# Rebalancing work between GpSimd, VectorE and ScalarE around the end of the memory stage and the dispatch stage

A Trainium2 kernel in raw Bass, reviewed for correctness before it was run.

## The reference

~~~python
import numpy as np
import jax
import jax.numpy as jnp
def _softmax(x, axis=-1):
    return jax.nn.softmax(x, axis=axis)
def _gelu(x):
    return jax.nn.gelu(x, approximate=True)
def _silu(x):
    return jax.nn.silu(x)
def _sigmoid(x):
    return jax.nn.sigmoid(x)
def _layernorm(x, axis=-1, eps=1e-05):
    m = jnp.mean(x, axis=axis, keepdims=True)
    v = jnp.var(x, axis=axis, keepdims=True)
    return (x - m) / jnp.sqrt(v + eps)
def _scatter_add(tgt, idx, src, axis=0):
    return tgt.at[idx].add(src)
def _segment_sum(src, seg, n):
    return jax.ops.segment_sum(src, seg, n)
kernel_name = 'mk_seq_postln_d1_jaxref_r8_d7ed37'
def setup_inputs(seed: int=0):
    np.random.seed(seed)
    _w = jnp.asarray
    def _L0_attn_setup():
        import jax, jax.numpy as jnp
        from jax import lax
        import numpy as np
        D_MODEL = 128
        K = 32
        K_Q = 4
        N_ANCHOR = 4
        N_DECAY = K - N_ANCHOR
        M = 8
        KS = 4
        H = D_MODEL // K
        N_REP = K // K_Q
        DIM_K = D_MODEL
        DIM_DECAY = K
        DIM_Q = K_Q * H * M * 2
        TOTAL = DIM_K + DIM_DECAY + DIM_Q
        B, L = (2, 256)
        key = jax.random.key(seed)
        ks = jax.random.split(key, 8)
        x = jax.random.normal(ks[0], (B, L, D_MODEL), jnp.float32)
        W_in = jax.random.normal(ks[1], (D_MODEL, TOTAL), jnp.float32) * D_MODEL ** (-0.5)
        conv_k = jax.random.normal(ks[2], (KS, 1, DIM_K + DIM_DECAY), jnp.float32) * 0.3
        grid = np.linspace(-np.pi / 3, np.pi / 3, M)
        theta = jnp.asarray(np.tile(grid.reshape(1, 1, 1, 1, M), (1, 1, K, H, 1)), jnp.float32)
        decay_slopes = jnp.log(jnp.exp(jnp.asarray(np.geomspace(0.001, 0.1, N_DECAY), jnp.float32)) - 1.0)
        anchor_slopes = jnp.log(jnp.exp(jnp.asarray(np.geomspace(0.01, 0.1, N_ANCHOR), jnp.float32)) - 1.0)
        score_scale = jnp.ones((K,), jnp.float32)
        lim = float(np.sqrt(6.0 / (H + H)))
        W_re = jax.random.uniform(ks[3], (H, H), jnp.float32, -lim, lim)
        W_im = jax.random.uniform(ks[4], (H, H), jnp.float32, -lim, lim)
        norm_scale = jnp.ones((2 * H,), jnp.float32)
        W_out = jax.random.normal(ks[5], (D_MODEL, D_MODEL), jnp.float32) * D_MODEL ** (-0.5)
        return dict(x=x, W_in=W_in, conv_k=conv_k, theta=theta, decay_slopes=decay_slopes, anchor_slopes=anchor_slopes, score_scale=score_scale, W_re=W_re, W_im=W_im, norm_scale=norm_scale, W_out=W_out)
    _L0_attn_in = _L0_attn_setup()
    def _L0_ffn_setup():
        import jax, jax.numpy as jnp
        import numpy as np
        TOP_K = 2
        def _mlp(x, w_fc, w_proj):
            return jnp.square(jax.nn.relu(x @ w_fc.T)) @ w_proj.T
        key = jax.random.key(seed)
        ks = jax.random.split(key, 6)
        B, S, D, E = (4, 256, 128, 8)
        d_ff = 4 * D
        x = jax.random.normal(ks[0], (B, S, D), dtype=jnp.float32)
        router_w = jax.random.normal(ks[1], (E, D), dtype=jnp.float32) * 0.02
        w_fc = jax.random.normal(ks[2], (E, d_ff, D), dtype=jnp.float32) * 0.02
        w_proj = jax.random.normal(ks[3], (E, D, d_ff), dtype=jnp.float32) * 0.02
        shared_fc = jax.random.normal(ks[4], (d_ff, D), dtype=jnp.float32) * 0.02
        shared_proj = jax.random.normal(ks[5], (D, d_ff), dtype=jnp.float32) * 0.02
        return {'x': x, 'router_w': router_w, 'w_fc': w_fc, 'w_proj': w_proj, 'shared_fc': shared_fc, 'shared_proj': shared_proj}
    _L0_ffn_in = _L0_ffn_setup()
    _d = {'L0_attn_x': _L0_attn_in['x'], 'L0_attn_W_in': _L0_attn_in['W_in'], 'L0_attn_conv_k': _L0_attn_in['conv_k'], 'L0_attn_theta': _L0_attn_in['theta'], 'L0_attn_decay_slopes': _L0_attn_in['decay_slopes'], 'L0_attn_anchor_slopes': _L0_attn_in['anchor_slopes'], 'L0_attn_score_scale': _L0_attn_in['score_scale'], 'L0_attn_W_re': _L0_attn_in['W_re'], 'L0_attn_W_im': _L0_attn_in['W_im'], 'L0_attn_norm_scale': _L0_attn_in['norm_scale'], 'L0_attn_W_out': _L0_attn_in['W_out'], 'L0_ffn_router_w': _L0_ffn_in['router_w'], 'L0_ffn_w_fc': _L0_ffn_in['w_fc'], 'L0_ffn_w_proj': _L0_ffn_in['w_proj'], 'L0_ffn_shared_fc': _L0_ffn_in['shared_fc'], 'L0_ffn_shared_proj': _L0_ffn_in['shared_proj']}
    _x0 = _d['L0_attn_x']
    _d['L0_attn_x'] = jax.random.normal(jax.random.fold_in(jax.random.key(seed), 1), (4, 1024, 128), dtype=_x0.dtype)
    del _x0
    return _d
def reference(L0_attn_x, L0_attn_W_in, L0_attn_conv_k, L0_attn_theta, L0_attn_decay_slopes, L0_attn_anchor_slopes, L0_attn_score_scale, L0_attn_W_re, L0_attn_W_im, L0_attn_norm_scale, L0_attn_W_out, L0_ffn_router_w, L0_ffn_w_fc, L0_ffn_w_proj, L0_ffn_shared_fc, L0_ffn_shared_proj):
    def _L0_attn_ref(x, W_in, conv_k, theta, decay_slopes, anchor_slopes, score_scale, W_re, W_im, norm_scale, W_out):
        import jax, jax.numpy as jnp
        from jax import lax
        import numpy as np
        D_MODEL = 128
        K = 32
        K_Q = 4
        N_ANCHOR = 4
        N_DECAY = K - N_ANCHOR
        M = 8
        KS = 4
        H = D_MODEL // K
        N_REP = K // K_Q
        DIM_K = D_MODEL
        DIM_DECAY = K
        DIM_Q = K_Q * H * M * 2
        TOTAL = DIM_K + DIM_DECAY + DIM_Q
        B, L = (2, 256)
        b, l, _ = x.shape
        z = x @ W_in
        z_mem = z[..., :DIM_K + DIM_DECAY]
        q_raw = z[..., DIM_K + DIM_DECAY:]
        zp = jnp.pad(z_mem, ((0, 0), (KS - 1, 0), (0, 0)))
        z_mem = lax.conv_general_dilated(zp, conv_k, window_strides=(1,), padding='VALID', dimension_numbers=('NWC', 'WIO', 'NWC'), feature_group_count=DIM_K + DIM_DECAY)
        k_val = z_mem[..., :DIM_K].reshape(b, l, K, H)
        s_raw = z_mem[..., -K:].reshape(b, l, K, 1)
        q = q_raw.reshape(b, l, K_Q, H, M, 2)
        q_re, q_im = (q[..., 0], q[..., 1])
        pos = jnp.arange(l, dtype=jnp.float32)
        slopes_d = jax.nn.softplus(decay_slopes).reshape(1, 1, N_DECAY, 1)
        dist = jnp.maximum(jnp.float32(l - 1) - pos, 0.0)
        lw_d = -slopes_d * dist[None, :, None, None]
        slopes_a = jax.nn.softplus(anchor_slopes).reshape(1, 1, N_ANCHOR, 1)
        lw_a = -slopes_a * pos[None, :, None, None]
        log_tw = jnp.concatenate([lw_d, lw_a], axis=2)
        log_p = jnp.clip(score_scale[None, None, :, None] * s_raw, -20.0, 20.0)
        p_w = jnp.exp(log_p + log_tw)
        phi = k_val[..., None] * theta
        re_k = jnp.cos(phi)
        im_k = jnp.sin(phi)
        den = jnp.cumsum(p_w[..., 0], axis=1)
        pwb = p_w[..., None]
        num_re = jnp.cumsum(pwb * re_k, axis=1)
        num_im = jnp.cumsum(pwb * im_k, axis=1)
        inv = lax.rsqrt(jnp.maximum(den, 0.0001))
        inv = (inv * inv)[..., None, None]
        s_re = (num_re * inv).reshape(b, l, K_Q, N_REP, H, M)
        s_im = (num_im * inv).reshape(b, l, K_Q, N_REP, H, M)
        qr = q_re.reshape(b, l, K_Q, 1, H, M)
        qi = q_im.reshape(b, l, K_Q, 1, H, M)
        out_re = jnp.sum(s_re * qr + s_im * qi, axis=-1).reshape(b, l, K, H)
        out_im = jnp.sum(s_im * qr - s_re * qi, axis=-1).reshape(b, l, K, H)
        y_re = out_re * norm_scale[:H] * jnp.diagonal(W_re)
        y_im = out_im * norm_scale[H:] * jnp.diagonal(W_im)
        y = jax.nn.silu((y_re + y_im).reshape(b, l, DIM_K))
        return y @ W_out
    def _L0_ffn_ref(x, router_w, w_fc, w_proj, shared_fc, shared_proj):
        import jax, jax.numpy as jnp
        import numpy as np
        TOP_K = 2
        def _mlp(x, w_fc, w_proj):
            return jnp.square(jax.nn.relu(x @ w_fc.T)) @ w_proj.T
        B, S, D = x.shape
        E = router_w.shape[0]
        T = B * S
        flat = x.reshape(T, D)
        logits = flat @ router_w.T
        probs = jax.nn.softmax(logits.astype(jnp.float32), axis=-1)
        topk_p, topk_i = jax.lax.top_k(probs, TOP_K)
        topk_w = (topk_p / jnp.maximum(topk_p.sum(-1, keepdims=True), 1e-09)).astype(flat.dtype)
        combine = jnp.zeros((T, E), dtype=flat.dtype)
        combine = combine.at[jnp.arange(T)[:, None], topk_i].add(topk_w)
        out = jnp.zeros_like(flat)
        for e in range(E):
            out = out + _mlp(flat, w_fc[e], w_proj[e]) * combine[:, e:e + 1]
        out = out + _mlp(flat, shared_fc, shared_proj)
        return out.reshape(B, S, D)
    x = L0_attn_x
    x = _layernorm(x + _L0_attn_ref(x, L0_attn_W_in, L0_attn_conv_k, L0_attn_theta, L0_attn_decay_slopes, L0_attn_anchor_slopes, L0_attn_score_scale, L0_attn_W_re, L0_attn_W_im, L0_attn_norm_scale, L0_attn_W_out), axis=-1)
    x = _layernorm(x + _L0_ffn_ref(x, L0_ffn_router_w, L0_ffn_w_fc, L0_ffn_w_proj, L0_ffn_shared_fc, L0_ffn_shared_proj), axis=-1)
    return x
_drawn_inputs = setup_inputs
def setup_inputs(seed=0):
    import zlib
    import numpy as np
    out = dict(_drawn_inputs(seed))
    spreads = {'L0_attn_score_scale': (1.0, 0.6), 'L0_attn_norm_scale': (1.0, 0.2)}
    factors = {'L0_attn_anchor_slopes': 35.712,
     'L0_ffn_router_w': 3.247,
     'L0_ffn_w_fc': 3.095,
     'L0_ffn_w_proj': 2.816}
    for name, (base, spread) in spreads.items():
        noise = np.random.default_rng([zlib.crc32(name.encode()), seed]).standard_normal(out[name].shape)
        drawn = base * np.exp(spread * noise) if base else spread * noise
        out[name] = jnp.asarray(drawn.astype(out[name].dtype))
    for name, factor in factors.items():
        out[name] = (out[name] * factor).astype(out[name].dtype)
    return out
~~~

## The kernel before

This version passed the check below.

Parts that the change does not touch are left out, as marked.

~~~python
from collections import namedtuple
from contextlib import ExitStack
import concourse.bass as bass
from concourse import mybir
ALU = mybir.AluOpType
ACT = mybir.ActivationFunctionType
AX = mybir.AxisListType
F32 = mybir.dt.float32
F32R = mybir.dt.float32r
I32 = mybir.dt.int32
U32 = mybir.dt.uint32
P = 128
D = 128
B, L = 4, 1024
TPB = L // P
NT = B * TPB
K, H, M, KQ = 32, 4, 8, 4
REP = K // KQ
KH = K * H
HM = H * M
NF = KH * M
TAPS = 4
HALO = TAPS - 1
E, FF = 8, 512
FC = FF // P
NE = E + 1
GT = 4
BLANK = 4
KG = 64
GK = KH // KG
U = 4
NG = NT // GT
NTOK = B * L
SG = NG // 2
NCONST = 22 + GK * M + KG + TAPS * KH
ROWS = 256
FULL = -(-(2 * NTOK - E * (ROWS - 1)) // ROWS)
HALF = (2 * NTOK - FULL * ROWS + E * (P - 1)) // P
TILES = FULL + HALF
REGION = NTOK
TABLE = E * REGION + E * ROWS
RW = D + 2
XR = 3
NOWHERE = 1 << 20
ROUND = 12582912.0
TURN = 6.283185
HALF_PI = 1.5707963267948966
EPS = 1e-5
WARMING = 5
ROOT_SEED = 0x5F375A00
POWERS = (0, 1, 2, 4, 6)
STEPS = 3
MemoryStage = namedtuple("MemoryStage", "sync background scalar gpsimd tensor vector y_done y_last frac_done k_kept q_kept "
                         "prod_done later_in x_tok_in table_set fills")
DispatchStage = namedtuple("DispatchStage", "sync scalar gpsimd tensor vector sent tabled experts_in")
RoutedStage = namedtuple("RoutedStage", "sync scalar gpsimd tensor vector scattered x_kept rel_done banks kept")
FinishStage = namedtuple("FinishStage", "sync scalar tensor vector")
def build(nc, x, x_T, w_mem, w_query, consts, dist, tabs, W_out, router_T, w_up, w_down, out):
    with ExitStack() as c:
        def sb(name, shape, dt=F32):
            return c.enter_context(nc.sbuf_tensor(name, shape, dt))
        x_tok = sb("x_tok", [P, NT, D])
        y_all = sb("y_all", [P, NT, KH])
# ... lines 64 to 74 left out
        table = nc.dram_tensor("table_scratch", (TABLE, RW), F32, kind="Internal").ap()
        pick_dram = nc.dram_tensor("pick_scratch", (2 * NTOK, D), F32, kind="Internal").ap()
        with ExitStack() as once:
            used_once = Setup(nc, once)
        early = Early(nc, c)
        mem = memory(nc, c, used_once, x_T, w_mem, w_query, consts, dist, tabs, W_out, router_T, x,
                     x_tok, y_all, ident, tri, rows, w_out, routerT, table)
        dis = dispatch(nc, c, early, mem, x_tok, y_all, ident, tri, rows, w_out, routerT, w_up, w_down, w1, w2,
                       expert, start, table)
        rou = routed(nc, c, dis, ident, w1, w2, expert, start, table, pick_dram)
# ... lines 85 to 99 left out
        @block.gpsimd
        def _(pool):
            tail, rest = dis.gpsimd(pool)
            mem.gpsimd(pool, tail)
# ... lines 104 to 119 left out
class Setup:
    def __init__(self, nc, c):
        def sb(name, shape, dt=F32):
            return c.enter_context(nc.sbuf_tensor("setup_" + name, shape, dt))
        QK = KQ * HM
# ... lines 125 to 136 left out
class Early:
    def __init__(self, nc, c):
        def sb(name, shape, dt=F32):
            return c.enter_context(nc.sbuf_tensor("dispatch_" + name, shape, dt))
        MOST = REGION // ROWS
# ... lines 142 to 178 left out
def memory(nc, outer, once, x_T, w_mem, w_query, consts_d, dist_d, tabs, W_out, router_T, x,
           x_tok, y_all, ident, tri, rows, w_out, routerT, table):
    with ExitStack() as c:
        def sb(name, shape, dt=F32):
            return c.enter_context(nc.sbuf_tensor("memory_" + name, shape, dt))
        def ps(name, shape):
            return c.enter_context(nc.psum_tensor("memory_" + name, shape, F32))
        def sem(name):
            return outer.enter_context(nc.semaphore("memory_" + name))
# ... lines 188 to 190 left out
        QK = KQ * HM
# ... lines 192 to 247 left out
        ph_done = sem("ph_done")
        rnd_done = sem("rnd_done")
        frac_done = sem("frac_done")
        abs_done = sem("abs_done")
        feat_done = sem("feat_done")
        wfeat_done = sem("wfeat_done")
        carry_due = sem("carry_due")
        carried = [sem(f"carried{b}") for b in range(B)]
        sum_done = sem("sum_done")
        prod_done = sem("prod_done")
        rows_kept = sem("rows_kept")
        red_done = sem("red_done")
        y_done = sem("y_done")
        y_last = sem("y_last")
        warmed = sem("warmed")
        blanked = sem("blanked")
        table_set = sem("table_set")
        HL = L // 2
        FILLS = TABLE // (P * BLANK)
        FIRST_FILL = 11
        CHUNKS = ((0, 256), (256, 512), (512, 1024))
        pq_v = pq[:].rearrange("p u c -> p (u c)")
        PART = CHUNKS[0][1]
        PARTS = L // PART
        z_at = [nsum[:, n * 512:n * 512 + HALO + PART] for n in range(PARTS)]
        p_at = (nsum[:, 0:256], pq_v[:, 0:256], pq_v)
        INVERT = {4: 0, 8: 1, 12: 2, 16: 3, 20: 4, 24: 5}
# ... lines 275 to 279 left out
        def sync(s):
# ... lines 281 to 290 left out
            s.dma_start(dist[:, CHUNKS[0][1]:], dist_d[:, CHUNKS[0][1]:]).then_inc(dist_in[1], 16)
            s.dma_start(rows[:], tabs[:, 2 * P:]).then_inc(later_in, 16)
            s.dma_start(w_out[:], W_out).then_inc(later_in, 16)
            s.dma_start(routerT[:], router_T).then_inc(later_in, 16)
        def background(s, weights):
            s.wait_ge(blanked, 1)
# ... lines 297 to 311 left out
        def scalar(act, tail):
# ... lines 313 to 332 left out
            def rounding(i):
                act.wait_ge(ph_done, i + 1)
                if i >= U:
                    act.wait_ge(sum_done, 2 * (i - U) + 2)
                nc.scalar.activation(feat[:, i % U, 0], ph[:], ACT.Copy, bias=ROUND).then_inc(rnd_done, 1)
            def fold(i):
                act.wait_ge(frac_done, i + 1)
                nc.scalar.activation(feat[:, i % U, 1], feat[:, i % U, 0], ACT.Abs).then_inc(abs_done, 1)
            def sine(i):
                nc.scalar.activation(feat[:, i % U, 0], feat[:, i % U, 0], ACT.Sin, scale=TURN).then_inc(feat_done, 1)
            def cosine(i):
                act.wait_ge(abs_done, i + 1)
                nc.scalar.activation(feat[:, i % U, 1], feat[:, i % U, 1], ACT.Sin, scale=-TURN, bias=half_pi[:]
                                     ).then_inc(feat_done, 1)
            def last_row(i, h):
                b = i % B
                act.wait_ge(prod_done, 2 * i + 1 + h)
                if i >= B:
                    act.wait_ge(carried[b], 16 * (i // B))
# ... lines 352 to 395 left out
        def gpsimd(pool, tail):
            n = [0]
            def link(ins):
                n[0] += 1
                ins.then_inc(pchain, 1)
                pool.wait_ge(pchain, n[0])
            pool.wait_ge(consts_in, 16)
            pool.wait_ge(th_scaled, 1)
            nc.gpsimd.tensor_tensor(th_f[:].rearrange("p g (k m) -> p g k m", m=M),
                                    band.unsqueeze(1).unsqueeze(3).broadcast_to([P, GK, KG, M]),
                                    theta4[:].unsqueeze(2).broadcast_to([P, GK, KG, M]), ALU.mult
                                    ).then_inc(th_made, 1)
            ex, zt, z2, acc = sp[:, 1:2], sp[:, 3:4], sp[:, 4:5], sp[:, 5:6]
            pool.wait_ge(soft_inv, 1)
            link(nc.gpsimd.tensor_tensor(zt, z2, ex, ALU.mult))
            link(nc.gpsimd.tensor_tensor(z2, zt, zt, ALU.mult))
# ... lines 412 to 415 left out
            nc.gpsimd.tensor_scalar(sp[:, 7:8], acc, sp[:, 6:7], -1.0, ALU.add, ALU.mult).then_inc(soft_done, 1)
            pool.wait_ge(coef_done, 1)
            pool.wait_ge(wq_in, 16)
            def by_h(v):
                return v.unsqueeze(1).unsqueeze(3).broadcast_to([P, KQ, H, M])
# ... lines 421 to 428 left out
            def weigh(i):
                j, b = i // B, i % B
                pool.wait_ge(p_kept, 1 if j < 2 else 2 if j < 4 else 3)
                pv = p_tok[:, j, b, :].unsqueeze(2).broadcast_to([P, K, HM])
                for h in range(2):
                    pool.wait_ge(feat_done, 2 * i + 1 + h)
                    v = feat[:, i % U, h].rearrange("p (k c) -> p k c", k=K)
                    nc.gpsimd.tensor_tensor(v, v, pv, ALU.mult).then_inc(wfeat_done, 1)
            def carry(i):
                b = i % B
                pool.wait_ge(wfeat_done, 2 * i + 2)
                pool.wait_ge(rows_kept, 2 * (i - B) + 2)
                nc.gpsimd.sem_inc(carry_due, 1)
                pool.dma_start(feat[0:1, i % U].rearrange("p h c -> p (h c)"), last_rows[32 * b + 31:32 * b + 32, :],
                               accum_op=ALU.add).then_inc(carried[b], 16)
            def scale(j):
                pool.wait_ge(red_done, GT * (j + 1))
                pool.wait_ge(inverted, j + 1)
                nc.gpsimd.tensor_tensor(
                    y_all[:, GT * j:GT * j + GT, :].rearrange("p b (k h) -> p b k h", h=H),
                    y_raw[:, j % 2].rearrange("p b (k h) -> p b k h", h=H),
                    inv_den[:, j].unsqueeze(3).broadcast_to([P, B, K, H]), ALU.mult).then_inc(y_done, 1)
            for i in range(NT):
                weigh(i)
                if i >= B:
                    carry(i)
                tail(i)
                if i % B == 3 and B < i < NT - 1:
                    scale(i // B - 1)
        def tensor(pe, tail):
            def scores(n):
                pe.wait_ge(x_in[min(n, 2)], 16)
                for b in range(B):
                    last = nc.tensor.matmul(z_at[n][b * K:(b + 1) * K], w_in[:, KH:KH + K],
                                            xT[:, b, n * PART:(n + 1) * PART + HALO], start=True, stop=True)
                last.then_inc(z_done, 1)
            def value(j, t):
                if t == 0:
                    pe.wait_ge(x_in[0 if j < 2 else 1 if j < 4 else 2], 16)
                    pe.wait_ge(k_kept, j + 1)
                ins = nc.tensor.matmul(pk[:], wconv[:, t, :], xT[:, :, j * P + t:j * P + t + P],
# ... lines 470 to 499 left out
            def queries(n):
# ... lines 501 to 504 left out
                elif n in (3, 6):
                    pe.wait_ge(den_kept, n // 3)
                pe.wait_ge(x_in[0 if n < 4 else 1 if n < 8 else 2], 16)
                for u in range(2):
                    j, b = (2 * n + u) // B, (2 * n + u) % B
# ... lines 510 to 525 left out
            def sums(i, halves=(0, 1)):
# ... lines 527 to 529 left out
                for h in halves:
                    pe.wait_ge(wfeat_done, 2 * i + 1 + h)
                    if i:
                        pe.wait_ge(prod_done, 2 * i - 1 + h)
                        if i <= NT - B:
                            pe.wait_ge(rows_kept, 2 * i - 1 + h)
# ... lines 536 to 583 left out
        def vector(dve, tail):
# ... lines 585 to 594 left out
            n[0] = 1
            nc.vector.memset(blank[:, :, D:D + 1].bitcast(U32), NOWHERE).then_inc(blanked, 1)
            dve.wait_ge(consts_in, 16)
            dve.wait_ge(w_arrived, 16)
# ... lines 599 to 605 left out
            link(nc.vector.tensor_tensor(coef[:].rearrange("p i h -> p (i h)"), norm8, diag8, ALU.mult))
            nc.vector.tensor_scalar(ncoef[:], coef[:], -1.0, None, ALU.mult).then_inc(coef_done, 1)
            dve.wait_ge(soft_exp, 1)
            link(nc.vector.tensor_scalar(sp[:, 3:4], sp[:, 1:2], 2.0, None, ALU.add))
# ... lines 610 to 630 left out
            def denominators(h):
# ... lines 632 to 635 left out
                nc.vector.tensor_tensor_scan(den[:, cols], one_row[:], pT[:, cols],
                                             den[:, HL - 1:HL] if h else 0.0, ALU.mult, ALU.add).then_inc(den_done, 1)
            def keep_den(h):
                dve.wait_ge(den_turned, h + 1)
                nc.vector.tensor_scalar(inv_den[:, 4 * h:4 * h + 4].rearrange("p j b k -> p (j b k)"), pq_v, 1e-4,
                                        None, ALU.max).then_inc(den_kept, 1)
            def invert(j):
                dve.wait_ge(den_kept, 1 + j // 4)
# ... lines 644 to 648 left out
            def fraction(i):
                dve.wait_ge(rnd_done, i + 1)
                v = feat[:, i % U, 0]
                nc.vector.scalar_tensor_tensor(v, v, -ROUND, ph[:], ALU.add, ALU.subtract).then_inc(frac_done, 1)
            def products(i):
                return prod if i <= NT - B else feat[:, (i - 1) % U]
            def read_out(i, halves=(0, 1)):
                j, b = i // B, i % B
                if b % 2 == 0:
                    dve.wait_ge(q_kept, i // 2 + 1)
                if 0 < i <= NT - B:
                    dve.wait_ge(red_done, i)
                for h in halves:
                    dve.wait_ge(sum_done, 2 * i + 1 + h)
                    nv = nsum[:, h * NF:(h + 1) * NF].rearrange("p (q r c) -> p q r c", q=KQ, r=REP)
                    qv = query[:, (i // 2) % 2, i % 2, h * QK:(h + 1) * QK].rearrange("p (q c) -> p q c", q=KQ)
                    nc.vector.tensor_tensor(products(i)[:, h, :].rearrange("p (q r c) -> p q r c", q=KQ, r=REP),
                                            nv, qv.unsqueeze(2).broadcast_to([P, KQ, REP, HM]), ALU.mult
                                            ).then_inc(prod_done, 1)
            def reduce(i):
                j, b = i // B, i % B
                dve.wait_ge(prod_done, 2 * i + 2)
                if b == 0 and j >= 2:
                    dve.wait_ge(y_done, j - 1)
                nc.vector.tensor_reduce(y_raw[:, j % 2, b, :], products(i)[:, 0:2].rearrange("p h (c m) -> p c h m", m=M),
                                        AX.XY, ALU.add).then_inc(red_done, 1)
            def scale_last(j):
                dve.wait_ge(red_done, GT * (j + 1))
                dve.wait_ge(inverted, j + 1)
                nc.vector.tensor_tensor(
                    y_all[:, GT * j:GT * j + GT, :].rearrange("p b (k h) -> p b k h", h=H),
                    y_raw[:, j % 2].rearrange("p b (k h) -> p b k h", h=H),
                    inv_den[:, j].unsqueeze(3).broadcast_to([P, B, K, H]), ALU.mult).then_inc(y_last, 1)
            filtered(0)
            fraction(0)
            decayed(0)
            filtered(1)
            decayed(1)
# ... lines 687 to 691 left out
            for i in range(NT):
                j, b = i // B, i % B
                if b % 2 == 0 and 0 < i < NT - 2:
                    q_part(i // 2)
                if i == 0:
# ... lines 697 to 700 left out
                if i + 3 < NT:
                    fraction(i + 3)
                read_out(i, (0, 1) if i else (1,))
                if i in (4, 10):
                    keep_den(i // 10)
                if i < NT - B:
                    reduce(i)
                elif i == NT - B + 1:
                    reduce(i - 1)
                if i == 0:
                    decayed(2)
                if i in INVERT:
                    invert(INVERT[i])
                if i == NT - 4:
                    q_part(NT // 2 - 1)
                tail(i)
            return reduce, invert, scale_last
        return MemoryStage(sync=sync, background=background, scalar=scalar, gpsimd=gpsimd, tensor=tensor, vector=vector,
                           y_done=y_done, y_last=y_last, frac_done=frac_done, k_kept=k_kept, q_kept=q_kept, prod_done=prod_done,
                           later_in=later_in, x_tok_in=x_tok_in, table_set=table_set, fills=FILLS)
def dispatch(nc, outer, early, mem, x_tok, y_all, ident, tri, rows, w_out, routerT, w_up, w_down, w1, w2,
             expert, start, table):
    MOST = REGION // ROWS
    LAST_REDUCES = {0: NT - 3, 1: NT - 2, 2: NT - 1}
    with ExitStack() as c:
        def sb(name, shape, dt=F32):
            return outer.enter_context(nc.sbuf_tensor("dispatch_" + name, shape, dt))
        def ps(name):
            return c.enter_context(nc.psum_tensor("dispatch_" + name, [P, GT * P], F32))
        def sem(name):
            return outer.enter_context(nc.semaphore("dispatch_" + name))
        xrow, x1T, syT, res, stats, mv = early.xrow, early.x1T, early.syT, early.res, early.stats, early.mv
        var, minus_half, root, newton = early.var, early.minus_half, early.root, early.newton
        off, lg, best, which, gap = early.off, early.lg, early.best, early.which, early.gap
        ratio, hot, sel, part, seen, base = early.ratio, early.hot, early.sel, early.part, early.seen, early.base
        hit, spot, slot, steps, fills = early.hit, early.spot, early.slot, early.steps, early.fills
# ... lines 737 to 743 left out
        pa = ps("pa")
        pb = ps("pb")
        sph = [ps(f"sph{i}") for i in range(2)]
        spo = ps("spo")
        ps("unused")
        px = ps("px")
        plr = ps("plr")
        pl, pr = plr[:, 0:GT * E], plr[:, GT * E:2 * GT * E + E]
        shared_in = sem("shared_in")
        experts_in = sem("experts_in")
        chain = sem("chain")
        ones_set = sem("ones_set")
        silu_done = sem("silu_done")
        yT_done = sem("yT_done")
        yT_kept = sem("yT_kept")
        proj_done = sem("proj_done")
        var_done = sem("var_done")
        root_done = sem("root_done")
        x1_done = sem("x1_done")
        row_done = sem("row_done")
        xT_done = sem("xT_done")
        xT_kept = sem("xT_kept")
        log_done = sem("log_done")
        log_kept = sem("log_kept")
        gap_done = sem("gap_done")
# ... lines 769 to 782 left out
        iota8 = rows[:, 0:E]
        token = rows[:, P:P + NT]
        def group(g):
            return slice(g * GT, (g + 1) * GT)
# ... lines 787 to 790 left out
        def tensor(pe):
            def turn_y(g):
# ... lines 793 to 795 left out
                else:
                    pe.wait_ge(mem.frac_done, NT)
                for t in range(GT):
                    last = nc.tensor.transpose(pa[:, t * P:(t + 1) * P], y_all[:, g * GT + t, :], ident[:])
                last.then_inc(yT_done, 1)
            def project(g):
# ... lines 802 to 804 left out
                else:
                    pe.wait_ge(mem.later_in, 48)
                for t in range(GT):
                    last = nc.tensor.matmul(pb[:, t * D:(t + 1) * D], syT[:, g % 2, t * P:(t + 1) * P], w_out[:],
                                            start=True, stop=True)
                last.then_inc(proj_done, 1)
            def turn_x(g):
# ... lines 812 to 814 left out
                else:
                    pe.wait_ge(mem.k_kept, TPB + 1)
                for t in range(GT):
                    last = nc.tensor.transpose(px[:, t * P:(t + 1) * P], xrow[:, 0, g * GT + t, 0:D], ident[:])
                last.then_inc(xT_done, 1)
            def route(g):
# ... lines 821 to 823 left out
                else:
                    pe.wait_ge(mem.q_kept, NT // 2)
                for t in range(GT):
                    last = nc.tensor.matmul(pl[:, t * E:(t + 1) * E], x1T[:, g % XR, t, :], routerT[:],
# ... lines 828 to 845 left out
            def up(g, q):
# ... lines 847 to 849 left out
                if n == 0:
                    pe.wait_ge(shared_in, 32)
                    pe.wait_ge(mem.prod_done, 2 * NT)
                nc.tensor.matmul(sph[q % 2][:], w1[:, E, q * P:(q + 1) * P],
                                 x1T[:, g % XR].rearrange("p t c -> p (t c)"), start=True, stop=True
# ... lines 855 to 917 left out
        def scalar(act):
            def silu(g):
                if g < TPB - 2:
                    act.wait_ge(mem.y_done, g + 1)
                else:
                    act.wait_ge(mem.y_last, g - (TPB - 2) + 1)
                v = y_all[:, group(g), :]
                nc.scalar.activation(v, v, ACT.Silu).then_inc(silu_done, 1)
# ... lines 926 to 930 left out
            def second_row(g):
                act.wait_ge(x1_done, g + 1)
                nc.scalar.copy(xrow[:, 1, group(g), 0:D], xrow[:, 0, group(g), 0:D]).then_inc(row_done, 1)
            def keep_x(g):
                act.wait_ge(xT_done, g + 1)
# ... lines 936 to 957 left out
            def tail(i):
# ... lines 959 to 962 left out
                if i == NT - 3:
                    for g in range(2, NG - 2):
                        silu(g)
                    nc.scalar.copy(tri_r[:], tri[:])
                    nc.scalar.activation(ones_r[:], tri[:], ACT.Copy, bias=1.0, scale=0.0).then_inc(ones_set, 1)
                    keep_y(1)
            def rest():
# ... lines 970 to 974 left out
                for g in range(NG):
# ... lines 976 to 978 left out
                    square(g, 0)
                    if 0 < g < NG - 1:
                        second_row(g + 1)
                    relu(g, 1)
                    if g == 0:
                        keep_x(1)
                    square(g, 1)
                    if g == 0:
                        second_row(1)
                    if 0 < g < NG - 1:
                        slope(g + 1)
                        weigh(g + 1)
                    relu(g, 2)
                    square(g, 2)
                    if g == 0:
                        slope(1)
                        weigh(1)
                    relu(g, 3)
                    square(g, 3)
                    if g in (2, 3):
                        silu(g + 4)
                    if g + 3 < NG:
                        keep_y(g + 3)
            return tail, rest
        def gpsimd(pool):
            def inverse_root(g):
                pool.wait_ge(var_done, g + 1)
                nc.gpsimd.tensor_tensor(root[:], var[:], minus_half[:], ALU.pow).then_inc(root_done, 1)
            def scatter(g):
                pool.wait_ge(row_done, g + 1)
                pool.wait_ge(weight_done, g + 1)
                pool.wait_ge(slot_done, g + 1)
                if g == 0:
                    pool.wait_ge(mem.table_set, 16 * mem.fills)
                for n in range(g * GT, (g + 1) * GT):
                    for r in range(2):
                        if n == g * GT + 2 and r == 1 and g + 2 in POWERS:
                            inverse_root(g + 2)
                        nc.gpsimd.indirect_dma_start(
                            out=table, in_=xrow[:, r, n, :], in_offset=None,
                            out_offset=bass.IndirectOffsetOnAxis(ap=slot[:, r, n:n + 1], axis=0)
                        ).then_inc(sent[r], 16)
            def tail(i):
                if i >= NT - 2:
                    inverse_root(i - (NT - 2))
            def rest():
                for g in range(NG):
                    scatter(g)
            return tail, rest
        def vector(dve):
            cnt = [0]
            def link(ins):
                cnt[0] += 1
                ins.then_inc(chain, 1)
                dve.wait_ge(chain, cnt[0])
            def constants():
                dve.wait_ge(mem.later_in, 48)
                nc.vector.memset(minus_half[:], -0.5)
                nc.vector.tensor_scalar(seen[:].rearrange("p s e -> p (s e)"), rows[:, 0:2 * E], 0.0, None, ALU.mult
                                        ).then_inc(seen_done, 1)
                nc.vector.tensor_scalar(off[:], iota8, float(REGION), -1.0, ALU.mult, ALU.add)
                nc.vector.tensor_scalar(steps[:, 0], rows[:, 0:MOST], float(ROWS), float(ROWS), ALU.mult, ALU.add)
                nc.vector.tensor_scalar(steps[:, 1], rows[:, 0:MOST], float(P), None, ALU.mult)
                nc.vector.memset(one8[:], 1.0)
                link(nc.vector.memset(used[:], 0.0))
            def tokens():
                for r in range(2):
                    last = nc.vector.tensor_scalar(xrow[:, r, :, D:D + 1].bitcast(U32), token.unsqueeze(2),
                                                   float(r * NTOK), None, ALU.add)
                link(last)
            def residual(g):
                dve.wait_ge(proj_done, g + 1)
                if g:
                    dve.wait_ge(x1_done, g)
                else:
                    dve.wait_ge(mem.x_tok_in, 16 * B)
                link(nc.vector.tensor_tensor(res[:].rearrange("p t c -> p (t c)"), pb[:],
                                             x_tok[:, group(g), :].rearrange("p t c -> p (t c)"), ALU.add))
                for t in range(GT):
                    last = nc.vector.bn_stats(stats[:, t, :], res[:, t, :])
                link(last)
                for t in range(GT):
                    last = nc.vector.bn_aggr(mv[:, t, :], stats[:, t, :])
                link(last)
                nc.vector.tensor_scalar(var[:], mv[:, :, 1], EPS, None, ALU.add).then_inc(var_done, 1)
            def normalise(g):
                dve.wait_ge(var_done, g + 1)
                if g in POWERS:
                    dve.wait_ge(root_done, POWERS.index(g) + 1)
                else:
                    link(nc.vector.tensor_scalar(bits[:], var[:].bitcast(I32), 1, None, ALU.logical_shift_right))
                    link(nc.vector.tensor_scalar(root[:].bitcast(I32), bits[:], -1.0, float(ROOT_SEED), ALU.mult, ALU.add))
                for n in range(1 if g in POWERS else STEPS):
                    link(nc.vector.tensor_tensor(newton[:, 0], var[:], root[:], ALU.mult))
                    link(nc.vector.scalar_tensor_tensor(newton[:, 1], newton[:, 0], -0.5, root[:], ALU.mult, ALU.mult))
                    link(nc.vector.scalar_tensor_tensor(root[:], newton[:, 1], 1.5, root[:], ALU.add, ALU.mult))
                for t in range(GT):
                    last = nc.vector.tensor_scalar(xrow[:, 0, g * GT + t, 0:D], res[:, t, :], mv[:, t, 0:1],
                                                   root[:, t:t + 1], ALU.subtract, ALU.mult)
                last.then_inc(x1_done, 1)
# ... lines 1079 to 1108 left out
            def add_shared(g):
                dve.wait_ge(down_done, g + 1)
                nc.vector.tensor_tensor(y_all[:, group(g), :], spo[:].rearrange("p (t c) -> p t c", c=D),
                                        xrow[:, 0, group(g), 0:D], ALU.add).then_inc(added, 1)
            def table_of_tiles():
                dve.wait_ge(total_done, 1)
# ... lines 1115 to 1129 left out
            def table_of_halves():
                n_e = pr[:, GT * E:]
                link(nc.vector.tensor_tensor(left[:], whole[:, 1], whole[:, 0], ALU.subtract))
                link(nc.vector.tensor_scalar(left[:], left[:], float(FULL), None, ALU.min))
                link(nc.vector.tensor_scalar(used[:, 1, 0:E], whole[:, 1], float(FULL), None, ALU.min))
                link(nc.vector.tensor_tensor(used[:, 0, 0:E], used[:, 1, 0:E], left[:], ALU.subtract))
                link(nc.vector.scalar_tensor_tensor(left[:], used[:, 0, 0:E], float(-ROWS), n_e, ALU.mult, ALU.add))
                link(nc.vector.tensor_tensor(fills[:], left[:].unsqueeze(2).broadcast_to([P, E, MOST]),
                                             steps[:, 1].unsqueeze(1).broadcast_to([P, E, MOST]), ALU.is_gt))
                link(nc.vector.tensor_reduce(halves[:, 0], fills[:], AX.X, ALU.add))
                link(nc.vector.tensor_tensor_scan(halves[:, 1], one8[:], halves[:, 0], 0.0, ALU.mult, ALU.add))
                link(nc.vector.tensor_tensor(stride[:], used[:, 0, 1:E + 1], used[:, 0, 0:E], ALU.subtract))
                link(nc.vector.tensor_scalar(stride[:], stride[:], float(ROWS), float(REGION), ALU.mult, ALU.add))
                link(nc.vector.scalar_tensor_tensor(stride[:], halves[:, 0], float(-P), stride[:], ALU.mult, ALU.add))
                link(nc.vector.tensor_scalar(base0[:], used[:, 0, 0:1], float(ROWS), None, ALU.mult))
                n = HALF
                pv = past[:, 0:n]
                dve.wait_ge(tabled, 1)
                link(nc.vector.tensor_tensor(pv, rows[:, 0:n].unsqueeze(2).broadcast_to([P, n, E]),
                                             halves[:, 1].unsqueeze(1).broadcast_to([P, n, E]), ALU.is_ge))
                link(nc.vector.tensor_reduce(owner[:, 0:n], pv, AX.X, ALU.add))
                link(nc.vector.tensor_tensor(pv, pv, stride[:].unsqueeze(1).broadcast_to([P, n, E]), ALU.mult))
                link(nc.vector.tensor_reduce(moved[:, 0:n], pv, AX.X, ALU.add))
                link(nc.vector.tensor_scalar(moved[:, 0:n], moved[:, 0:n], base0[:], None, ALU.add))
                nc.vector.tensor_scalar(expert[:, FULL:], owner[0:1, 0:n], float(E - 1), None, ALU.min)
                nc.vector.scalar_tensor_tensor(start[:, FULL:], rows[0:1, 0:n], float(P), moved[0:1, 0:n], ALU.mult,
                                               ALU.add).then_inc(tabled, 1)
            def tail(i):
                if i == 0:
                    constants()
                elif i == NT - 4:
                    tokens()
                    residual(0)
                elif i == NT - 3:
                    normalise(0)
                elif i == NT - 2:
                    residual(1)
                    choose(0)
            def rest(reduce, invert, scale_last):
                place(0)
                count(0)
                normalise(1)
                for g in range(NG):
                    if g >= 2:
                        add_shared(g - 2)
                    if g + 2 < NG:
                        residual(g + 2)
                    if g + 1 < NG:
                        choose(g + 1)
                    if g + 2 < NG:
                        normalise(g + 2)
                    if g + 1 < NG:
                        place(g + 1)
                        count(g + 1)
                    else:
                        table_of_tiles()
                    if g in LAST_REDUCES:
                        reduce(LAST_REDUCES[g])
                    if g == 0:
                        invert(TPB - 2)
                        scale_last(TPB - 2)
                    elif g == 2:
                        invert(TPB - 1)
                        scale_last(TPB - 1)
                add_shared(NG - 2)
                table_of_halves()
                add_shared(NG - 1)
            return tail, rest
        return DispatchStage(sync=sync, scalar=scalar, gpsimd=gpsimd, tensor=tensor, vector=vector,
                             sent=sent, tabled=tabled, experts_in=experts_in)
def routed(nc, outer, dis, ident, w1, w2, expert, start, table, pick_dram):
    HALVES = ROWS // P
    U = 4
    XU = 8
    with ExitStack() as c:
        def sb(name, shape, dt=F32):
            return c.enter_context(nc.sbuf_tensor("routed_" + name, shape, dt))
        def ps(name, shape):
            return c.enter_context(nc.psum_tensor("routed_" + name, shape, F32))
        def sem(name):
            return outer.enter_context(nc.semaphore("routed_" + name))
# ... lines 1211 to 1245 left out
        def sync(sp):
# ... lines 1247 to 1259 left out
            tiles(lambda: None, load)
        def gpsimd(pool):
            def body(t, u):
                pool.wait_ge(kept, t + 1)
                for h in range(height(t)):
                    nc.gpsimd.indirect_dma_start(
                        out=pick_dram, in_=ob[:, u, h, :], in_offset=None,
                        out_offset=bass.IndirectOffsetOnAxis(ap=xg[:, t % XU, h, D:D + 1].bitcast(U32), axis=0),
                        bounds_check=2 * NTOK - 1, oob_is_err=False).then_inc(scattered[u], 16)
            tiles(lambda: None, body)
        def tensor(pe):
# ... lines 1271 to 1378 left out
def finish(nc, outer, rou, ident, y_all, eps, warm, pick_dram, out):
    with ExitStack() as c:
        def sb(name, shape, dt=F32):
            return c.enter_context(nc.sbuf_tensor("finish_" + name, shape, dt))
        def sem(name):
            return outer.enter_context(nc.semaphore("finish_" + name))
        PARTS = [(g, range(GT)) for g in range(NG - 1)] + [(NG - 1, range(0, 2)), (NG - 1, range(2, GT))]
        BY_DVE = (0, NG - 1, NG)
# ... lines 1387 to 1393 left out
        both = [c.enter_context(nc.psum_tensor(f"finish_both{g}", [P, GT * D], F32)) for g in range(NG)]
# ... lines 1395 to 1514 left out
def kernel(**inputs):
# ... lines 1516 to 1526 left out
    consts[:, 0] = np.tile(np.concatenate([flat("decay_slopes"), flat("anchor_slopes")]), B)
    consts[:, 1] = np.tile(flat("score_scale"), B)
    consts[:, 2:6] = np.tile(conv[:, KH:KH + K].T, (B, 1))
# ... lines 1530 to 1532 left out
    consts[:, 22:38] = np.tile(flat("theta").reshape(GK, KG, M).transpose(1, 0, 2).reshape(KG, GK * M), (2, 1))
    consts[:, 38:102] = np.tile(np.eye(KG), (2, 1))
# ... lines 1535 to 1557 left out
    args = [nc.dram_tensor(n, a.shape, mb.dt.float32, kind="ExternalInput").ap() for n, a in arrays.items()]
    out = nc.dram_tensor("out", (B, L, D), mb.dt.float32, kind="ExternalOutput").ap()
# ... lines 1560 to 1563 left out
~~~

## The change

The change takes load off VectorE where the memory stage hands over to dispatch. GpSimd pre-adds the two halves of the products of trips NT-3 and NT-2, so VectorE reduces half as many elements. GpSimd also writes the token numbers into `xrow` during an early trip, when it has slack. The last reductions, inversions and scalings move one group later, the matching `silu` calls follow them, and groups 4 and 6 now take their inverse root from VectorE's Newton steps.

~~~diff
--- before.py
+++ after.py
@@ -47,9 +47,9 @@
 HALF_PI = 1.5707963267948966
 EPS = 1e-5
 WARMING = 5
 ROOT_SEED = 0x5F375A00
-POWERS = (0, 1, 2, 4, 6)
+POWERS = (0, 1, 2)
 STEPS = 3
 MemoryStage = namedtuple("MemoryStage", "sync background scalar gpsimd tensor vector y_done y_last frac_done k_kept q_kept "
                          "prod_done later_in x_tok_in table_set fills")
 DispatchStage = namedtuple("DispatchStage", "sync scalar gpsimd tensor vector sent tabled experts_in")
@@ -256,8 +256,9 @@
         sum_done = sem("sum_done")
         prod_done = sem("prod_done")
         rows_kept = sem("rows_kept")
         red_done = sem("red_done")
+        halves_added = sem("halves_added")
         y_done = sem("y_done")
         y_last = sem("y_last")
         warmed = sem("warmed")
         blanked = sem("blanked")
@@ -447,12 +448,19 @@
                 nc.gpsimd.tensor_tensor(
                     y_all[:, GT * j:GT * j + GT, :].rearrange("p b (k h) -> p b k h", h=H),
                     y_raw[:, j % 2].rearrange("p b (k h) -> p b k h", h=H),
                     inv_den[:, j].unsqueeze(3).broadcast_to([P, B, K, H]), ALU.mult).then_inc(y_done, 1)
+            def add_halves(i):
+                pool.wait_ge(prod_done, 2 * i + 2)
+                v = feat[:, (i - 1) % U]
+                nc.gpsimd.tensor_tensor(v[:, 0], v[:, 0], v[:, 1], ALU.add).then_inc(halves_added, 1)
             for i in range(NT):
                 weigh(i)
                 if i >= B:
                     carry(i)
+                if i == NT - 1:
+                    add_halves(NT - 3)
+                    add_halves(NT - 2)
                 tail(i)
                 if i % B == 3 and B < i < NT - 1:
                     scale(i // B - 1)
         def tensor(pe, tail):
@@ -669,10 +677,16 @@
                 j, b = i // B, i % B
                 dve.wait_ge(prod_done, 2 * i + 2)
                 if b == 0 and j >= 2:
                     dve.wait_ge(y_done, j - 1)
-                nc.vector.tensor_reduce(y_raw[:, j % 2, b, :], products(i)[:, 0:2].rearrange("p h (c m) -> p c h m", m=M),
-                                        AX.XY, ALU.add).then_inc(red_done, 1)
+                if i in (NT - 3, NT - 2):
+                    dve.wait_ge(halves_added, i - (NT - 4))
+                    nc.vector.tensor_reduce(y_raw[:, j % 2, b, :], products(i)[:, 0].rearrange("p (c m) -> p c m", m=M),
+                                            AX.X, ALU.add).then_inc(red_done, 1)
+                else:
+                    nc.vector.tensor_reduce(y_raw[:, j % 2, b, :],
+                                            products(i)[:, 0:2].rearrange("p h (c m) -> p c h m", m=M),
+                                            AX.XY, ALU.add).then_inc(red_done, 1)
             def scale_last(j):
                 dve.wait_ge(red_done, GT * (j + 1))
                 dve.wait_ge(inverted, j + 1)
                 nc.vector.tensor_tensor(
@@ -720,9 +734,9 @@
                            later_in=later_in, x_tok_in=x_tok_in, table_set=table_set, fills=FILLS)
 def dispatch(nc, outer, early, mem, x_tok, y_all, ident, tri, rows, w_out, routerT, w_up, w_down, w1, w2,
              expert, start, table):
     MOST = REGION // ROWS
-    LAST_REDUCES = {0: NT - 3, 1: NT - 2, 2: NT - 1}
+    LAST_REDUCES = {1: NT - 3, 2: NT - 2, 3: NT - 1}
     with ExitStack() as c:
         def sb(name, shape, dt=F32):
             return outer.enter_context(nc.sbuf_tensor("dispatch_" + name, shape, dt))
         def ps(name):
@@ -752,8 +766,9 @@
         shared_in = sem("shared_in")
         experts_in = sem("experts_in")
         chain = sem("chain")
         ones_set = sem("ones_set")
+        tokens_set = sem("tokens_set")
         silu_done = sem("silu_done")
         yT_done = sem("yT_done")
         yT_kept = sem("yT_kept")
         proj_done = sem("proj_done")
@@ -987,17 +1002,17 @@
                         second_row(1)
                     if 0 < g < NG - 1:
                         slope(g + 1)
                         weigh(g + 1)
+                    if g in (3, 4):
+                        silu(g + 3)
                     relu(g, 2)
                     square(g, 2)
                     if g == 0:
                         slope(1)
                         weigh(1)
                     relu(g, 3)
                     square(g, 3)
-                    if g in (2, 3):
-                        silu(g + 4)
                     if g + 3 < NG:
                         keep_y(g + 3)
             return tail, rest
         def gpsimd(pool):
@@ -1008,18 +1023,26 @@
                 pool.wait_ge(row_done, g + 1)
                 pool.wait_ge(weight_done, g + 1)
                 pool.wait_ge(slot_done, g + 1)
                 if g == 0:
+                    pool.wait_ge(tokens_set, 2)
                     pool.wait_ge(mem.table_set, 16 * mem.fills)
                 for n in range(g * GT, (g + 1) * GT):
                     for r in range(2):
-                        if n == g * GT + 2 and r == 1 and g + 2 in POWERS:
+                        if n == g * GT + 1 and r == 1 and g + 2 in POWERS:
                             inverse_root(g + 2)
                         nc.gpsimd.indirect_dma_start(
                             out=table, in_=xrow[:, r, n, :], in_offset=None,
                             out_offset=bass.IndirectOffsetOnAxis(ap=slot[:, r, n:n + 1], axis=0)
                         ).then_inc(sent[r], 16)
+            def tokens():
+                pool.wait_ge(mem.later_in, 48)
+                for r in range(2):
+                    nc.gpsimd.tensor_scalar(xrow[:, r, :, D:D + 1].bitcast(U32), token.unsqueeze(2),
+                                            float(r * NTOK), None, ALU.add).then_inc(tokens_set, 1)
             def tail(i):
+                if i == 2:
+                    tokens()
                 if i >= NT - 2:
                     inverse_root(i - (NT - 2))
             def rest():
                 for g in range(NG):
@@ -1040,13 +1063,8 @@
                 nc.vector.tensor_scalar(steps[:, 0], rows[:, 0:MOST], float(ROWS), float(ROWS), ALU.mult, ALU.add)
                 nc.vector.tensor_scalar(steps[:, 1], rows[:, 0:MOST], float(P), None, ALU.mult)
                 nc.vector.memset(one8[:], 1.0)
                 link(nc.vector.memset(used[:], 0.0))
-            def tokens():
-                for r in range(2):
-                    last = nc.vector.tensor_scalar(xrow[:, r, :, D:D + 1].bitcast(U32), token.unsqueeze(2),
-                                                   float(r * NTOK), None, ALU.add)
-                link(last)
             def residual(g):
                 dve.wait_ge(proj_done, g + 1)
                 if g:
                     dve.wait_ge(x1_done, g)
@@ -1157,9 +1175,8 @@
             def tail(i):
                 if i == 0:
                     constants()
                 elif i == NT - 4:
-                    tokens()
                     residual(0)
                 elif i == NT - 3:
                     normalise(0)
                 elif i == NT - 2:
@@ -1184,12 +1201,12 @@
                     else:
                         table_of_tiles()
                     if g in LAST_REDUCES:
                         reduce(LAST_REDUCES[g])
-                    if g == 0:
+                    if g == 1:
                         invert(TPB - 2)
                         scale_last(TPB - 2)
-                    elif g == 2:
+                    elif g == 3:
                         invert(TPB - 1)
                         scale_last(TPB - 1)
                 add_shared(NG - 2)
                 table_of_halves()
~~~

## The check

The check is the build for the chip, then a run in the instruction-level simulator with its race detector on. The run must end, and the outputs must be finite and agree with the reference within bounds. The ways it can end:

A. it passes
B. a data race: two accesses to the same memory (SBUF, PSUM or DRAM) that nothing orders, a PSUM bank conflict among them
C. a semaphore race: a wait that different increments can meet, or an increment or clear that is not ordered with a wait and can change what the wait sees
D. deadlock or hang: instructions wait on each other for ever, whether the build finds the cycle, the simulator stops, or the run times out
E. NaN or inf turns up in an output or on the way
F. wrong values: finite, but they differ from the reference by more than the check allows
G. a read of memory that was never written or still holds another tile's data, or an access out of bounds
H. the build refuses the kernel: no space, an operand or instruction that the hardware rules do not allow, or a check of the builder such as low-precision accumulation
I. the chip stops the program with an error

## The review, before the run

**Token column of `xrow` (least trusted).** The two writes of `xrow[:, r, :, D:D + 1]` move from VectorE at `i == NT - 4` to GpSimd at `i == 2`.
- The value and its reader are ordered. `rows` is covered by `pool.wait_ge(mem.later_in, 48)`, which is three DMAs of 16. The scatter waits `tokens_set` for 2, which is both writes.
- The address is the problem. `Setup` is built inside `with ExitStack() as once:`, which closes before `early = Early(nc, c)`. `Early` therefore takes the bytes that `Setup` gave back, and memory() still uses them through `once`.
- `xrow` heads the list of `Early` tiles. It takes 2·32·130·4 = 33,280 bytes per partition, so it probably covers all of `Setup`. The token write touches 4 bytes in every 520 across that span.

What orders the write after the last use of the setup tiles?
- In its loop GpSimd has by trip 2 waited only for `p_kept` 1, `feat_done` 6 and `later_in` 48.
- `feat_done` 6 needs `fraction(2)`. It does not need VectorE's `decayed(2)`, which runs in trip 0 after `fraction(3)`, `read_out` and `reduce(0)`.
- The DMA into `dist[:, 256:]` signals `dist_in[1]`, which GpSimd does not wait for itself, but VectorE waits for it in `decayed(1)`, before `fraction(2)`.
- `den` lives longer still. `keep_den` runs at i = 4 and i = 10 after `den_turned`.

The declarations are hidden, so whether `dist`, `pT` and `den` are in `Setup` is an inference.
- The space estimate favours it. The outer tiles take about 72 KB, `Early` about 50 KB, and the per-trip memory tiles about 87 KB (`feat` alone is 32 KB). That fills the roughly 208 KiB usable per partition, as the Trainium skill's SBUF page gives it.
- The old placement favours it too. `constants()` already used `rows` at trip 0, yet `tokens()` was kept apart until trip 28.
- If any of these large tiles lies under `xrow`, the token write is unordered against its readers.

**`halves_added`.** `add_halves(29)` and `add_halves(30)` wait `prod_done` 60 and 62. Their slots (i-1)%4 are 0 and 1, matching `products(i)`. Trips 28 and 29 last used these slots as features, and `read_out` already waited for their sums. VectorE waits `halves_added` for 1 and 2. Reducing `products(i)[:, 0]` over m gives [P,128]. Safe.

**Progress on GpSimd at trip 31.** `prod_done` 62 comes from VectorE trip 30. VectorE reaches it after `root_done` 1, which GpSimd posts at trip 30. There is no cycle.

**`POWERS`.** Roots 0 and 1 come from GpSimd trips 30 and 31, and root 2 from `scatter(0)`. `POWERS.index(g) + 1` gives 1, 2, 3. Groups 4 and 6 take the path that 3, 5 and 7 already used. Three Newton steps are accurate enough. Moving `inverse_root(2)` two scatters earlier adds no new dependency.

**Late reductions.** `reduce(29)`, `reduce(30)` and `reduce(31)` run in groups 1, 2 and 3. `scale_last(6)` needs `red_done` 28 and `scale_last(7)` needs 32, and both are met in VectorE order. `y_raw` is not rewritten afterwards. Routed loads into reused memory presumably wait for all scatters; the last of these needs `place(7)`, which comes after `reduce(31)`.

**`silu` order.** `silu(6)` now sits in ScalarE group 3 before `relu(3, 2)`, and `keep_y(6)` still follows it. The same holds for 7 in group 4. `y_last` 1 and 2 come from VectorE groups 1 and 3, ahead of `residual(6)` and `residual(7)`. The remaining doubt is TensorE's hidden order. A `turn_y(6)` issued before `up(3, 1)` or `route(4)` would deadlock, because ScalarE passes `relu(3, 1)` and `weigh(4)` first.

**Builder.** GpSimd `tensor_scalar` is already used here, though not with a U32 output. All operands are in SBUF. Two more semaphores should fit.

Chances: A 0.34, B 0.49, C 0.01, D 0.06, E 0.01, F 0.03, G 0.03, H 0.02, I 0.01.

Forecast: B

## The result

The version failed with a data race.

~~~text
RaceCondition: Single-core race (core 0)
READ(setup_th_f) without proper synchronization with prior op WRITE(dispatch_xrow) which is Pool instruction #31, but this READ is only synchronized with Pool instructions through #25.
Prior Instruction I-2300 :  PL TensorScalarPtr out=[dt.uint32@dispatch_xrow_set+4288:[[8320, 128], [130, 32]]] in=[dt.float32@rows_set+128:[[160, 128], [1, 32]], 4096] op0=AluOpType.add reverse0=False op1=AluOpType.bypass reverse1=False apply_transpose=False is_tensor_scalar_addr=False is_scalar_tensor_tensor=False is_tensor_tensor_scan=False negate_second_output=False  update:S[dispatch_tokens_set]++1
Current Instruction I-3145 :  PE Matmult wait:S[memory_frac_done]>=4 out=[dt.float32@memory_ph_set:[[1024, 128], [1, 512]]] in=[dt.float32@setup_th_f_set:[[1024, 64], [1, 512]], dt.float32@setup_k_val_set+512:[[1024, 64], [1, 128]]] start_tensor_calc=True stop_tensor_calc=True tile_size=(64, 128) tile_position=(0, 0) 
~~~

## The repair

A later version passed the same check. Against the failing version:

~~~diff
--- before.py
+++ after.py
@@ -1030,23 +1030,24 @@
                     for r in range(2):
                         if n == g * GT + 1 and r == 1 and g + 2 in POWERS:
                             inverse_root(g + 2)
                         nc.gpsimd.indirect_dma_start(
                             out=table, in_=xrow[:, r, n, :], in_offset=None,
                             out_offset=bass.IndirectOffsetOnAxis(ap=slot[:, r, n:n + 1], axis=0)
                         ).then_inc(sent[r], 16)
             def tokens():
                 pool.wait_ge(mem.later_in, 48)
+                pool.wait_ge(mem.frac_done, NT)
                 for r in range(2):
                     nc.gpsimd.tensor_scalar(xrow[:, r, :, D:D + 1].bitcast(U32), token.unsqueeze(2),
                                             float(r * NTOK), None, ALU.add).then_inc(tokens_set, 1)
             def tail(i):
-                if i == 2:
+                if i == NT - 3:
                     tokens()
                 if i >= NT - 2:
                     inverse_root(i - (NT - 2))
             def rest():
                 for g in range(NG):
                     scatter(g)
             return tail, rest
         def vector(dve):
             cnt = [0]
~~~

## Which parts matter

Each of these was run through the same check:

- only the part of the repair at lines 1039 to 1039 (from `for r in range(2):`) of the failing version: deadlocked ("DeadlockException: Deadlock detected! / simulate(): machine quiescent with 14 timeline(s) still parked — deadlock: /   core 0 I-2300: parked on SemWait { wait: SyncWait { sync_type: semaphore, id: 140, ant_name: Some("memory_frac_done"), wait_mode: sem_ge_imm, wait_value: Some(32), wait_reg: None }, receive_overhead_ns: 35 }")
- only the part of the repair at lines 1043 to 1043 (from `if i == 2:`) of the failing version: failed with a data race ("RaceCondition: Single-core race (core 0) / WRITE(dispatch_xrow) without proper synchronization with prior op READ(setup_th_f) which is PE instruction #278, but this WRITE is only synchronized with PE instructions through #271. / Prior Instruction I-3641 :  PE Matmult wait:S[memory_frac_done]>=31 out=[dt.float32@memory_ph_set:[[1024, 128], [1, 512]]] in=[dt.float32@setup_th_f_set:[[1024, 64], [1, 512]], dt.float32@setup_k_val_set+896:[[1024, 64], [1, 128]]] start_tensor_calc=True stop_tensor_calc=True tile_size=(64, 128) tile_position=(0, 0) ")

## Why

**The shared bytes.** `with ExitStack() as once:` closes before `early = Early(nc, c)`. Tiles of `Early` therefore occupy bytes that `Setup` had, while `memory()` still uses the setup tiles through `once`. The tool's message confirms one such pair: `dispatch_xrow` lies over `setup_th_f`.

**The early write.** The change moved the token column from VectorE's `tail(NT - 4)` to `if i == 2:` on GpSimd. In the message the output offset is 4288 = 32·130 + 128, and the immediate is 4096. That is the `r = 1` write of `xrow[:, r, :, D:D + 1]`.

`tokens()` waited only for `mem.later_in`, which protects its input `rows`. `tokens_set` protects its reader, the scatter. Nothing protected the previous user of the output bytes.

**The late reads.** `th_f` is a constant that TensorE multiplies with `k_val` to make `ph`, and the two race messages show these reads going on. One matmul waits `memory_frac_done` for 4 and a later one for 31.

The reported read waits for 4 and is ordered only after Pool #25, while the write is Pool #31. Counted as two per `weigh` and two for `tokens()`, #30 and #31 are the token writes and #25 ends `weigh(0)`. That fits TensorE having waited only for trip 0's weighed features. The matmul and the token write then have no order.

**Why the old place was safe.** At trip 28 VectorE runs `fraction(i + 3)`, which is `fraction(31)`, before `tail(28)`. It has then waited `rnd_done` 32, hence `ph_done` 32, so the last read of `th_f` was over.

**The repair needs both lines, as the partial runs show.**
- Only `pool.wait_ge(mem.frac_done, NT)` at trip 2 deadlocks. In Pool order the wait in `tail(2)` stands before `weigh(3)`. `read_out(3)` needs `sum_done` 7, which needs `wfeat_done` 7 from `weigh(3)`. VectorE issues `fraction(6)` and stops in `read_out(3)`, so `frac_done` ends near 7 and never reaches 32.
- Only `if i == NT - 3:` still races, now as a write after a read. At trip 29 GpSimd has waited `feat_done` 60, which covers `fraction(29)` and the matmul behind it. The matmul that waits `memory_frac_done` for 31 is not covered.
- Together they pass. `fraction(31)` comes in VectorE's trip 28. `rounding(31)` needs `sum_done` 56, so it needs `weigh(27)`, which GpSimd has already issued by trip 29.

This is a cure. The wait follows the last reader of the old tile, and the write stands where that wait can be met. The `for r` line and the calls around the two edited lines are context.

The shorter `POWERS`, `halves_added`, the later reductions, the `silu` order and the earlier `inverse_root` are unchanged by the repair and pass, so they have no part in the fault.

**Not settled.** The declarations of `Setup` are left out. How much of `th_f` lies under the token columns, and whether other setup tiles such as `k_val` were also hit, is not shown. The tool stopped at the first conflict.

## On a chip

By the code it would do harm, and not only when timing is unlucky. A matmul that waits `frac_done` for i needs `rounding(i - 1)`, hence `sums(i - 5)` and `weigh(i - 5)`, so from i = 8 on it comes after the token write and reads token numbers wherever the token columns lie over `th_f`. The token numbers up to 8191, stored as integers, read as float32 values next to zero, so the phases of the struck columns would become about zero: finite wrong values, though their size against the check's bounds was not run.

## The review in hindsight

The forecast was right. The deciding step was to ask not what orders the write before its reader, but what orders it "after the last use of the setup tiles", having seen that `once` closes before `Early` is built.

One real flaw: its list of victims was `dist`, `pT` and `den`, and the tile that the message names is `th_f`. The membership of `Setup` is left out above, so that could only be guessed. Still, `th_f` is visible as a constant made once on GpSimd, the kind of tile likely to be read until the last trip.

The review also used the old placement only as a hint that `tokens()` "was kept apart until trip 28". The printed loop says more. `if i + 3 < NT:` makes trip 28 the trip of `fraction(31)`, the last one, so the old place stood behind the last phase. `pe.wait_ge(mem.frac_done, NT)` in `turn_y` shows the same event already used as a signal. Following that would have named the missing wait, not only the missing order.

## What to carry to other kernels

When a write moves to an earlier point or to another engine, check three things: its inputs are ready, its reader waits, and all earlier users of the bytes it lands on, on every engine, have finished. Such a user may work on a tile of another name whose allocation scope closed earlier. Before moving such a write, find what its old place gave for free through program order, here the last `fraction`. A wait that replaces that order must also stand where the waiting engine's own later work is not needed to meet it, or the race turns into a deadlock.
